# A change to a kernel

A Trainium2 kernel in raw Bass. Each change is traced through the code before it is run; then its result is given, and at the end why.

## The inputs

From the reference program:

~~~python
kernel_name = 'mk_xattn_ffn_d1_seqx_r4_0907f7'
~~~

The reference program's inputs, by name, type and shape:

~~~text
x: float32 [16, 112, 1024]
ctx_4096: float32 [16, 375, 1024]
L0_xattn_Wq: float32 [1024, 1024]
L0_xattn_Wk: float32 [1024, 256]
L0_xattn_Wv: float32 [1024, 256]
L0_xattn_Wo: float32 [1024, 1024]
L0_ffn_w1: float32 [3584, 1024]
L0_ffn_w1_scale: float32 [28, 8]
L0_ffn_w3: float32 [3584, 1024]
L0_ffn_w3_scale: float32 [28, 8]
L0_ffn_w2: float32 [1024, 3584]
L0_ffn_w2_scale: float32 [8, 28]
~~~

## The kernel

This version passes the check below. Parts that the changes do not touch are left out, as marked.

~~~python
def build_program(nc, x, ctx, wq, wk, wv, wo, w1, w1_scale, w3, w3_scale, w2, w2_scale, out):
    import concourse.bass as bass
    from concourse import mybir
    from contextlib import ExitStack
    f32, f32r = mybir.dt.float32, mybir.dt.float32r
    ALU, AX, ACT = mybir.AluOpType, mybir.AxisListType, mybir.ActivationFunctionType
    P = 128
    B, SQ, D = x.shape
    SK = ctx.shape[1]
    KV = wk.shape[1]
    HD = 32
    NKV = KV // HD
    J = D // KV
    NH = NKV * J
    R = P // HD
    NG = NKV // R
    KT = D // P
    TOK = B * SQ
    GB = 4
    GT = GB * SQ
    CK = 125
    NC = SK // CK
    SKP = SK + 1
# ... lines 24 to 34 left out
    FB = 512
    EPS = 1e-5
    SCALE = HD ** -0.5
    assert NC * CK == SK and MT * P == HALF and GT <= FB and TB <= FB
    q_scr = nc.dram_tensor("q_scratch", [B, 2, P, NG, J * SQ], f32).ap()
    k_scr = nc.dram_tensor("k_scratch", [2, 2, NG, P, SKP], f32).ap()
    a_scr = nc.dram_tensor("attn_scratch", [P, NG * J, TOK], f32).ap()
# ... lines 42 to 47 left out
    def sem(name):
        return top.enter_context(nc.semaphore(name))
    def split_product(pe, acc, lhs, rhs, first, last, onto=False):
        (lh, ll), (rh, rl) = lhs, rhs
        pe.matmul(acc, lh, rh, start=first, stop=False, skip_group_check=onto)
        pe.matmul(acc, lh, rl, start=False, stop=False, skip_group_check=onto)
        return pe.matmul(acc, ll, rh, start=False, stop=last, skip_group_check=onto)
    def to_lo(dst, src, hi):
        return nc.vector.tensor_tensor(dst, src, hi.bitcast(f32), ALU.subtract)
    def wait(eng, s, value):
        if not isinstance(value, int) or value > 0:
            eng.wait_ge(s, value)
    with top:
        ident = top.enter_context(nc.sbuf_tensor("ident", [P, P], f32))
        neghalf = top.enter_context(nc.sbuf_tensor("neghalf", [P, 1], f32))
        bank = [top.enter_context(nc.psum_tensor(f"bank{i}", [P, FB], f32)) for i in range(8)]
        hold = top.enter_context(nc.sbuf_tensor("hold", [1, 3], f32))
        consts = sem("consts")
        stash = top.enter_context(nc.sbuf_tensor("stash", [P, 12, D], f32))
        ctx_in = stash[0:CK, 0:2 * NC, :].rearrange("p (s c) n -> p s c n", s=2)
        wkv_raw = stash[:, 8:12, :].rearrange("p a (b n) -> p (a b) n", n=2 * KV)
        wo_raw = stash[:, 0:KT, :]
        attn_in, x_in = stash[:, 8:10, :].rearrange("p s (c q) -> p s c q", q=P), stash[:, 10:12, :]
        raw = stash[:, 0:2, :].rearrange("p a (c n) -> p (a c) n", n=DQ)
        raw2 = stash[:, 0:2, :].rearrange("p a (c n) -> p (a c) n", n=2 * BL)
        wT = stash[:, 2:6, :].rearrange("p (m r) (b n) -> p m r b n", m=2, n=P)
        S = stash[:, 6:8, :].rearrange("p a (c b n) -> p (a c) b n", c=2, n=P)
        hb = stash[:, 8:12, :].rearrange("p (e a) (c n) -> p e (a c) n", e=2, c=2)
        sc13 = top.enter_context(nc.sbuf_tensor("sc13", [P, 2, NI, 2], f32))
        sc2 = top.enter_context(nc.sbuf_tensor("sc2", [P, KT, NP], f32))
# ... lines 78 to 84 left out
        q_stored = [sem(f"q_stored{c}") for c in range(NG * J)]
# ... lines 86 to 91 left out
        def load_ctx(sp, n, slot):
            for c in range(NC):
                sp.dma_start(ctx_in[:, slot, c, :], ctx[bass.ds(n, 1), c * CK:(c + 1) * CK, :]
                             .rearrange("b k n -> k (b n)")).then_inc(c_loaded[slot], 16)
        def load_wo(sp):
            rows = wo.rearrange("(g r j d) n -> g j r d n", g=NG, r=R, j=J)
            for c in range(KT):
                for r in range(R):
                    sp.dma_start(wo_raw[r * HD:(r + 1) * HD, c, :], rows[c // J, c % J, r]
# ... lines 101 to 113 left out
        sc_in = stash[:, 2, 0:3 * NI * KT].rearrange("p (m n) -> p m n", m=3)
# ... lines 115 to 129 left out
        def queries():
            with ExitStack() as st:
                def sb(name, shape, dt=f32):
                    return st.enter_context(nc.sbuf_tensor("q_" + name, shape, dt))
                wraw = stash[:, 0:KT, :]
                w_h, w_l = sb("w_h", [P, KT, NG * J, P], f32r), sb("w_l", [P, KT, NG * J, P], f32r)
                xn = sb("xn", [SQ, GB, D])
                stats, aggr = sb("stats", [SQ, 2, 6]), sb("aggr", [SQ, 2, 2])
                veps, rstd = sb("veps", [SQ, 2]), sb("rstd", [SQ, 2])
                xT_h, xT_l = sb("xT_h", [P, 2, KT, GT], f32r), sb("xT_l", [P, 2, KT, GT], f32r)
                q_h, q_l = sb("q_h", [P, NG * J, GT], f32r), sb("q_l", [P, NG * J, GT], f32r)
                w_loaded = [sem(f"q_w_loaded{k}") for k in range(KT)] + [sem("q_w_rest_loaded")]
                w_hi, w_lo = sem("q_w_hi"), sem("q_w_lo")
# ... lines 143 to 147 left out
                NGRP, C = B // GB, NG * J
                assert C == 2 * GB
                def perm(a, g):
                    return a[:, :, g * J * P:(g + 1) * J * P].rearrange(
                        "p k (r j d) -> p k j r d", r=R, j=J)
                def wcols(a, k, g):
                    return a[:, k, g * J:(g + 1) * J, :].rearrange("p j (r d) -> p j r d", r=R)
                def xT_part(a, grp, n):
                    s, kh = n // 2, n % 2
                    return a[:, grp % 2, 4 * kh:4 * kh + 4, s * SQ:(s + 1) * SQ]
                def next_norm(grp, c):
                    t = GB * (grp + 1) + (c + 1) // 2
                    return t if c % 2 and t < B else None
                W_START = (), (), (0, 1), range(2, KT)
                with nc.Block() as block:
                    @block.sync
                    def _(sp):
# ... lines 165 to 169 left out
                        def load_w(g, k):
                            cols = slice(g * J * P, (g + 1) * J * P)
# ... lines 172 to 188 left out
                        for grp in range(NGRP):
                            for c in range(C):
                                sp.wait_ge(p_lo, C * grp + c + 1)
                                g, cols = c // J, slice(c % J * SQ, (c % J + 1) * SQ)
                                for hl, buf in enumerate((q_h, q_l)):
                                    sp.dma_start(
                                        q_scr[GB * grp:GB * (grp + 1), hl, :, g, cols].rearrange(
                                            "b p q -> p b q"),
                                        buf[:, c, :].bitcast(f32).rearrange("p (b q) -> p b q", q=SQ)
                                        ).then_inc(q_stored[c], 16)
                                t = GB * (grp + 2) + c // 2
                                if c % 2 and t < B:
                                    load_x(t)
                            if grp == 0:
                                sp.wait_ge(w_lo, KT * NG)
# ... lines 204 to 206 left out
                    def _(pool):
# ... lines 208 to 213 left out
                        for t in range(B):
                            pool.wait_ge(veps_done, t + 1)
                            wait(pool, xn_done, t - 1)
                            pool.tensor_tensor(rstd[:, t % 2:t % 2 + 1], veps[:, t % 2:t % 2 + 1],
                                               neghalf[0:SQ, :], ALU.pow).then_inc(rstd_done, 1)
                    @block.vector
                    def _(dve):
                        def statistics(t):
# ... lines 222 to 231 left out
                            nc.vector.tensor_scalar(veps[:, slot:slot + 1], aggr[:, slot, 1:2],
                                                    EPS, None, ALU.add).then_inc(veps_done, 1)
# ... lines 234 to 238 left out
                        def split_w(g, k):
                            dve.wait_ge(w_hi, KT * g + k + 1)
                            to_lo(wcols(w_l, k, g), perm(wraw, g)[:, k], wcols(w_h, k, g)
                                  ).then_inc(w_lo, 1)
                        def split_x(grp, n):
                            dve.wait_ge(xT_hi, 2 * GB * grp + n + 1)
                            to_lo(xT_part(xT_l, grp, n),
                                  bank[n % 2][:, 0:4 * SQ].rearrange("p (k q) -> p k q", k=4),
# ... lines 247 to 263 left out
                        for grp in range(NGRP):
                            for c in range(C):
# ... lines 266 to 268 left out
                                to_lo(q_l[:, c, :], bank[2 + c % 2][:, 0:GT], q_h[:, c, :]
# ... lines 270 to 273 left out
                                if next_norm(grp, c) is not None:
                                    normalise(next_norm(grp, c))
                                    if next_norm(grp, c) + 1 < B:
                                        statistics(next_norm(grp, c) + 1)
                    @block.scalar
                    def _(act):
# ... lines 280 to 286 left out
                        def split_x(grp, n):
# ... lines 288 to 290 left out
                            nc.scalar.activation(
                                xT_part(xT_h, grp, n),
                                bank[n % 2][:, 0:4 * SQ].rearrange("p (k q) -> p k q", k=4),
# ... lines 294 to 299 left out
                        for grp in range(NGRP):
                            for c in range(C):
# ... lines 302 to 305 left out
                                nc.scalar.activation(q_h[:, c, :], bank[2 + c % 2][:, 0:GT],
# ... lines 307 to 311 left out
                    def _(pe):
                        def transposes(grp, n):
# ... lines 314 to 316 left out
                            for k in range(4):
                                kk = 4 * kh + k
                                last = pe.transpose(bank[n % 2][:, k * SQ:(k + 1) * SQ],
                                                    xn[:, s, kk * P:(kk + 1) * P],
                                                    ident[0:SQ, 0:SQ])
# ... lines 322 to 325 left out
                        for grp in range(NGRP):
                            pe.wait_ge(xT_lo, 2 * GB * (grp + 1))
                            for c in range(C):
                                wait(pe, p_lo, C * grp + c - 1)
                                for k in range(KT):
                                    if grp == 0 and c % J == 0:
                                        pe.wait_ge(w_lo, KT * (c // J) + k + 1)
                                    last = split_product(
                                        pe, bank[2 + c % 2][:, 0:GT],
# ... lines 335 to 340 left out
        def attention():
            with ExitStack() as st:
                def sb(name, shape, dt=f32):
                    return st.enter_context(nc.sbuf_tensor("a_" + name, shape, dt))
                w_h, w_l = sb("w_h", [P, KT, 2 * KV], f32r), sb("w_l", [P, KT, 2 * KV], f32r)
                cT_h, cT_l = sb("cT_h", [P, 2, KT, SKP], f32r), sb("cT_l", [P, 2, KT, SKP], f32r)
                k_h, k_l = sb("k_h", [P, NG, SKP], f32r), sb("k_l", [P, NG, SKP], f32r)
                kst = sb("kst", [98, 2, NKV, SKP], f32r)
# ... lines 349 to 361 stand in the diff
                k_done, k_hi, k_lo = sem("a_k_done"), sem("a_k_hi"), sem("a_k_lo")
                v_done, v_out, v_moved = sem("a_v_done"), sem("a_v_out"), sem("a_v_moved")
                k_stored = sem("a_k_stored")
                kq_loaded = [[sem(f"a_kq_loaded{s}{g}") for g in range(NG)] for s in range(2)]
                s_done, max_done = sem("a_s_done"), sem("a_max_done")
# ... lines 367 to 370 left out
                sums_done, l_copied = sem("a_sums_done"), sem("a_l_copied")
                o_copied, l_inverted, o_scaled = sem("a_o_copied"), sem("a_l_inv"), sem("a_o_scaled")
                NT = 2 * NC
                NU = NG * NC * R
# ... lines 375 to 379 left out
                for m, counts in enumerate(KV_TILES):
                    assert sum(counts) == KT
# ... lines 382 to 385 left out
                    KV_OUT[at] = m
                HEADS, h0 = [], 0
                for s in range(STEPS):
                    n = 0 if s >= STEPS - 2 else 2 if s in (18, 24) else 1
                    HEADS.append(range(h0, h0 + n))
# ... lines 391 to 399 stand in the diff
                    return pj_bank[(m + par) % 2]
                def t_bank(par, n):
                    return pj_bank[(n + (n < NT - 1) + par) % 2]
                def nm_bank(par):
                    return pj_bank[1 - par]
                def accumulated(eng, pb, m):
                    if m < NG:
                        eng.wait_ge(k_lo, NG * pb + m + 1)
                    else:
                        wait(eng, v_out, NC * pb + m - NG + 1)
                def cT_part(cT, par, n):
                    c, kh = n // 2, n % 2
                    return cT[:, 1 - par, 4 * kh:4 * kh + 4, c * CK:(c + 1) * CK]
                def w_tiles(b, n):
                    return () if not first(b) else (n,) if n < NT - 1 else range(n, KT)
                def each(eng, body):
# ... lines 416 to 420 left out
                    with eng.Fori(1, B // 2 - 2) as i:
                        body(i, 0, True, True, True, True)
                        body(i, 1, True, True, True, True)
                    body(B // 2 - 2, 0, True, True, True, True)
                    body(B // 2 - 2, 1, False, True, True, True)
                    body(B // 2 - 1, 0, False, False, True, True)
                    body(B // 2 - 1, 1, False, False, False, True)
                with nc.Block() as block:
                    @block.sync
                    def _(sp):
                        def store(b, g):
                            sp.wait_ge(o_scaled, NG * b + g + 1)
                            sp.dma_start(a_scr[:, g * J:(g + 1) * J, bass.ds(b * SQ, SQ)],
                                         o[:, g, :].rearrange("p (j q) -> p j q", j=J)
                                         ).then_inc(o_stored[g], 16)
                        def body(i, par, trans, proj, score, attn):
                            b = 2 * i + par
                            pb = b + 2
                            if attn:
                                sp.wait_ge(nm_lo, b + 1)
                                for row, src in ((96, nm_h), (97, nm_l)):
# ... lines 442 to 449 stand in the diff
                            if isinstance(b, int) and b == B - 2:
                                sp.wait_ge(t_done, NT * B)
                                sp.wait_ge(v_moved, B)
                                load_wo(sp)
                            if isinstance(b, int) and b == -2:
                                for stored in q_stored:
                                    sp.wait_ge(stored, 32 * (B // GB))
                            if proj:
                                sp.wait_ge(k_lo, NG * (pb + 1))
                                for hl, buf in enumerate((k_h, k_l)):
                                    sp.dma_start(k_scr[par, hl].rearrange("g p n -> p g n"),
                                                 buf[:, :, :].bitcast(f32)).then_inc(k_stored, 16)
# ... lines 462 to 468 stand in the diff
                            pb = b + 2
                            wait(sp, st_done, NU * b + NC * R * (g + 1))
                            heads = slice(g * R, (g + 1) * R)
                            for m, (khl, qhl) in enumerate(((0, 0), (1, 0), (0, 1))):
                                rows = slice(m * HD, (m + 1) * HD)
                                sp.dma_start(kst[rows, par, heads, :].bitcast(f32),
                                             k_scr[par, khl, g].rearrange("(r d) n -> d r n", r=R)
                                             ).then_inc(kq_loaded[par][g], 16)
                                sp.dma_start(qst[rows, par, heads, :].bitcast(f32),
                                             q_scr[bass.ds(pb, 1), qhl, :, g].rearrange(
# ... lines 479 to 485 stand in the diff
                    @block.gpsimd
                    def _(pool):
                        pool.memset(ones[:], 1.0).then_inc(ready, 1)
                        pool.wait_ge(ready, 1)
                        pool.memset(kst[96:98, :, :, :].bitcast(f32).rearrange("p s g n -> p (s g n)"), 1.0
                                    ).then_inc(ready, 1)
                        pool.wait_ge(ready, 2)
                        for cT in (cT_h, cT_l):
# ... lines 494 to 507 stand in the diff
                            pool.wait_ge(o_copied, n + 1)
                            pool.wait_ge(l_inverted, J * (n + 1))
                            pool.tensor_tensor(o[:, g, :], o[:, g, :], l[:, g, :], ALU.mult
                                               ).then_inc(o_scaled, 1)
# ... lines 512 to 525 stand in the diff
                        def invert(b, g, j):
                            dve.wait_ge(l_copied, NG * b + g + 1)
                            part = l[:, g, j * SQ:(j + 1) * SQ]
                            nc.vector.reciprocal(part, part).then_inc(l_inverted, 1)
                        def body(i, par, trans, proj, score, attn):
                            b = 2 * i + par
                            sb_, pb, tb = b + 1, b + 2, b + 3
                            for s in range(STEPS):
                                if attn and s == 0:
                                    dve.wait_ge(nmT_done, b + 1)
                                    wait(dve, nm_loaded[1 - par], 32 * (i + par))
                                    nc.vector.tensor_copy(nm_h[:], nm_bank(par)[0:NH, 0:SQ]
                                                          ).then_inc(nm_hi, 1)
                                    dve.wait_ge(nm_hi, b + 1)
                                    to_lo(nm_l[:], nm_bank(par)[0:NH, 0:SQ], nm_h[:]
                                          ).then_inc(nm_lo, 1)
                                if score:
# ... lines 543 to 549 stand in the diff
                                    m = KV_OUT[s]
                                    if m < NG:
                                        dve.wait_ge(k_hi, NG * pb + m + 1)
                                        to_lo(k_l[:, m, :], kv_bank(par, m)[:, 0:SKP], k_h[:, m, :]
                                              ).then_inc(k_lo, 1)
                                    else:
                                        c = m - NG
                                        dve.wait_ge(v_done, NC * pb + c + 1)
                                        if c == 0:
                                            wait(dve, v_moved, pb)
                                        nc.vector.tensor_copy(vnew[:, c, :],
                                                              kv_bank(par, m)[0:CK, 0:KV]
                                                              ).then_inc(v_out, 1)
                                if trans and s in T_STEP:
                                    n = T_STEP[s]
                                    dve.wait_ge(t_hi, NT * tb + n + 1)
                                    to_lo(cT_part(cT_l, par, n), t_bank(par, n)[:, 0:4 * CK].rearrange(
                                        "p (k n) -> p k n", k=4), cT_part(cT_h, par, n)
                                        ).then_inc(t_lo, 1)
                                    for k in w_tiles(b, n):
                                        dve.wait_ge(w_hi, k + 1)
                                        to_lo(w_l[:, k, :], wkv_raw[:, k, :], w_h[:, k, :]
                                              ).then_inc(w_lo, 1)
                                if score and s == 10:
                                    dve.wait_ge(v_out, NC * (sb_ + 1))
# ... lines 575 to 589 stand in the diff
                        def copy_out(b, g):
                            act.wait_ge(pv_done, NC * (NG * b + g + 1))
                            wait(act, o_stored[g], 16 * b)
                            nc.scalar.activation(o[:, g, :], o_bank[:, 0:J * SQ], ACT.Copy
                                                 ).then_inc(o_copied, 1)
                        def copy_sums(b, g):
                            act.wait_ge(sums_done, NG * b + g + 1)
                            wait(act, o_scaled, NG * (b - 1) + g + 1)
                            nc.scalar.activation(l[:, g, :], l_bank[:, 0:J * SQ], ACT.Copy
                                                 ).then_inc(l_copied, 1)
                        def body(i, par, trans, proj, score, attn):
                            b = 2 * i + par
                            pb, tb = b + 2, b + 3
                            for s in range(STEPS):
                                if proj and s in KV_OUT and KV_OUT[s] < NG:
# ... lines 605 to 608 left out
                                    nc.scalar.activation(k_h[:, g, :], kv_bank(par, g)[:, 0:SKP], ACT.Copy
                                                         ).then_inc(k_hi, 1)
                                if trans and s in T_STEP:
                                    n = T_STEP[s]
                                    act.wait_ge(t_done, NT * tb + n + 1)
                                    if n == 0:
                                        wait(act, v_done, NC * pb)
                                    nc.scalar.activation(cT_part(cT_h, par, n),
                                                         t_bank(par, n)[:, 0:4 * CK].rearrange(
                                                             "p (k n) -> p k n", k=4), ACT.Copy
                                                         ).then_inc(t_hi, 1)
# ... lines 620 to 631 stand in the diff
                                    act.wait_ge(st_done, NU * b + u + 1)
                                    if isinstance(b, int) and b == 0 and u == 0:
                                        for stored in q_stored:
                                            act.wait_ge(stored, 32 * (B // GB))
                                    if r == 0:
                                        wait(act, pv_done, NC * (NG * b + g - 1) + c + 1)
                                        if c != 1:
                                            wait(act, all_added if c == 2 else two_added, NG * b + g)
                                    nc.scalar.activation(pr[0:CK, r, c, :],
                                                         st_bank[u % 3][0:CK, 0:J * SQ], ACT.Exp,
                                                         scale=SCALE).then_inc(exp_done, 1)
# ... lines 643 to 658 stand in the diff
                            sb_, pb, tb = b + 1, b + 2, b + 3
                            for s in range(STEPS):
                                for h in HEADS[s] if score else ():
                                    g, j = h // J, h % J
# ... lines 663 to 670 stand in the diff
                                if attn and s == 0:
                                    pe.wait_ge(max_done, NH * (b + 1))
                                    done = NC * (b + 2)
                                    pe.wait_ge(v_out, min(done, NC * B) if isinstance(done, int)
                                               else done)
                                    pe.transpose(nm_bank(par)[0:NH, 0:SQ], nm[:, par, :],
                                                 ident[0:SQ, 0:SQ]).then_inc(nmT_done, 1)
                                if trans and s in T_STEP:
                                    n = T_STEP[s]
                                    c, kh = n // 2, n % 2
                                    if n == 0:
                                        pe.wait_ge(c_loaded[1 - par], 16 * NC * (i + 2 + par))
                                    if n == NT - 1:
                                        pe.wait_ge(t_lo, NT * tb + n)
                                    elif n == 0 and attn:
                                        pe.wait_ge(nm_lo, b + 1)
                                    elif proj:
# ... lines 688 to 690 left out
                                    for k in range(4):
                                        kk = 4 * kh + k
                                        last = pe.transpose(t_bank(par, n)[:, k * CK:(k + 1) * CK],
                                                            ctx_in[:, 1 - par, c, kk * P:(kk + 1) * P],
                                                            ident[0:CK, 0:CK])
                                    last.then_inc(t_done, 1)
                                if proj and s in KV_AT:
                                    m, ks = KV_AT[s]
                                    if m == 0 and ks[0] == 0:
                                        if isinstance(b, int) and b == -2:
                                            pe.wait_ge(w_lo, KT)
                                            pe.wait_ge(ready, 4)
                                        pe.wait_ge(t_lo, NT * (pb + 1))
                                    elif ks[0] == 0:
                                        if trans:
                                            pe.wait_ge(t_lo, NT * tb + m)
                                        elif m == 1:
# ... lines 708 to 710 left out
                                    for k in ks:
                                        if m < NG:
                                            part = slice(m * P, (m + 1) * P)
                                            last = split_product(
                                                pe, kv_bank(par, m)[:, 0:SKP],
# ... lines 716 to 718 left out
                                        else:
                                            keys = slice((m - NG) * CK, (m - NG + 1) * CK)
                                            last = split_product(
                                                pe, kv_bank(par, m)[0:CK, 0:KV],
# ... lines 723 to 727 left out
                                if attn and 0 <= s - U0 < NU:
                                    u = s - U0
                                    g, c, r = u // (NC * R), u // R % NC, u % R
                                    if u == 0:
                                        pe.wait_ge(nm_loaded[par], 32 * (i + 1))
                                    wait(pe, exp_done, NU * b + u - 2)
                                    pe.matmul(st_bank[u % 3][0:CK, 0:J * SQ],
# ... lines 735 to 747 stand in the diff
                                        for r in range(R):
                                            h = (g * R + r) * HD
                                            last = pe.matmul(
                                                o_bank[r * HD:(r + 1) * HD, 0:J * SQ],
# ... lines 752 to 758 stand in the diff
                C = NG * J
                def sb(name, shape, dt=f32):
                    return st.enter_context(nc.sbuf_tensor(f"m_{name}", shape, dt))
                def s_(name):
                    return sem(f"m_{name}")
                w_h, w_l = sb("w_h", [P, C, D], f32r), sb("w_l", [P, C, D], f32r)
                a_h, a_l = sb("a_h", [P, 2, C, P], f32r), sb("a_l", [P, 2, C, P], f32r)
                yb, xn = sb("yb", [P, 2, D]), sb("xn", [P, 2, KT, P])
                xs = sb("xs", [P, 2, KT, P])
                stats, aggr = sb("stats", [P, 2, 6]), sb("aggr", [P, 2])
                veps, rstd = sb("veps", [P, 1]), sb("rstd", [P, 1])
                w_hi, w_lo = s_("w_hi"), s_("w_lo")
# ... lines 771 to 775 left out
                o_bank, t_bank = bank[0:2], bank[2:4]
                with nc.Block() as block:
                    @block.sync
                    def _(sp):
                        for stored in o_stored:
                            sp.wait_ge(stored, 16 * B)
                        load_tile(sp, 1)
                        sp.wait_ge(w_lo, C)
# ... lines 784 to 812 left out
                    def _(act):
# ... lines 814 to 829 left out
                        act.wait_ge(wo_loaded, 16 * R * C)
# ... lines 831 to 843 left out
                    def _(dve):
# ... lines 845 to 848 left out
                        def residual_norm(t):
# ... lines 850 to 852 left out
                            for n in range(2):
                                cols = slice(n * FB, (n + 1) * FB)
                                dve.wait_ge(o_done, 2 * t + n + 1)
                                nc.vector.tensor_tensor(yb[:, slot, cols], o_bank[n][:, :],
                                                        x_in[:, slot, cols], ALU.add
# ... lines 858 to 866 left out
                            nc.vector.tensor_scalar(veps[:], aggr[:, 1:2], EPS, None, ALU.add
# ... lines 868 to 876 left out
                        for c in range(C):
                            dve.wait_ge(w_hi, c + 1)
                            to_lo(w_l[:, c, :], wo_raw[:, c, :], w_h[:, c, :]).then_inc(w_lo, 1)
                        split_attention(1)
                        for stored in o_stored:
                            dve.wait_ge(stored, 16 * B)
                        residual_norm(0)
                        for t in range(1, NT_TOK):
# ... lines 885 to 887 left out
                            ahead.vector(t, t_out, w_lo)
                    @block.tensor
                    def _(pe):
                        def product(slot, n, c):
                            cols = slice(n * FB, (n + 1) * FB)
                            return split_product(
                                pe, o_bank[n][:, :], (a_h[:, slot, c, :], a_l[:, slot, c, :]),
# ... lines 895 to 911 left out
                        for c in range(C):
                            pe.wait_ge(w_lo, c + 1)
# ... lines 914 to 921 left out
        def ffn(xT):
            with ExitStack() as st:
                def sb(name, shape, dt=f32):
                    return st.enter_context(nc.sbuf_tensor("g_" + name, shape, dt))
                def s_(name):
                    return sem("g_" + name)
                WH, WL = sb("WH", [P, 7, KH, P], f32r), sb("WL", [P, 7, KH, P], f32r)
                t1 = sb("t1", [P, KH, TB])
# ... lines 930 to 933 left out
                w_hi, w_lo, x_hi, x_lo = s_("w_hi"), s_("w_lo"), s_("x_hi"), s_("x_lo")
# ... lines 935 to 939 left out
                A_, B_, C_, D_ = ([bank[j], bank[j + 4]] for j in range(4))
# ... lines 941 to 968 left out
                def act_scale_raw(mi, s):
                    p, m = mi // 2, mi % 2
                    nc.scalar.wait_ge(raw_loaded, 64 * (mi + 1))
                    for a in range(2):
                        part = raw[:, 4 * a:4 * a + 4, s * P:(s + 1) * P]
                        nc.scalar.activation(part, part, ACT.Copy,
                                             scale=sc13[:, m, 2 * p + a, s:s + 1]
# ... lines 976 to 997 left out
                def dve_sums(mi):
# ... lines 999 to 1004 left out
                    wait(nc.vector, w_lo, 7 * mi)
                    nc.vector.tensor_tensor(s1, a21, a22, ALU.add).then_inc(S_made, 1)
# ... lines 1007 to 1011 left out
                def dve_split_w(mi, i):
                    nc.vector.wait_ge(w_hi, 7 * mi + i + 1)
                    to_lo(WL[:, i, :, :], w_source(mi, i), WH[:, i, :, :]).then_inc(w_lo, 1)
# ... lines 1015 to 1028 left out
                class Ahead:
# ... lines 1030 to 1044 left out
                    def vector(t, turned, wo_split):
                        if t == 7:
                            nc.vector.wait_ge(wo_split, NG * J)
# ... lines 1048 to 1064 left out
                XH, XL = sb("XH", [P, 7, KH, TB], f32r), sb("XL", [P, 7, KH, TB], f32r)
                su, Sh = sb("su", [P, 3, TB]), sb("Sh", [P, 4, TB])
# ... lines 1067 to 1074 left out
                unit = stash[:, 0:8, :].rearrange("p a (c n) -> p (a c) n", n=FB)
                BC = 4
                NC_B = -(-NP // BC)
                V = unit[:, BC:BC + MT, :]
# ... lines 1079 to 1125 left out
                def down_sync(sp):
                    of = out.rearrange("b q n -> (b q) n")
                    def store(i, t):
                        r, c = FINAL[i]
                        sp.wait_ge(out_, MT * sorted(FINAL).index(i) + t + 1)
                        for at, n, tok in rows(r, t):
                            sp.dma_start(of[tok:tok + n, c * FB:(c + 1) * FB],
                                         part(r, c, t)[at:at + n, :]).then_inc(y_stored, 16)
                    for n in range(N):
# ... lines 1135 to 1145 left out
                        if n and (n - 1) // MT in FINAL:
                            store((n - 1) // MT, (n - 1) % MT)
                    store(6, MT - 1)
# ... lines 1149 to 1191 left out
                def down_vector():
                    def out_tile(n):
                        i, t = n // MT, n % MT
                        acc, v = bank[n % 8][:, :], V[:, t, :]
                        nc.vector.wait_ge(done, n + 1)
                        def into(r, c, src):
                            return nc.vector.tensor_tensor(part(r, c, t), src, part(r, c, t), ALU.add)
                        if i == 0:
                            nc.vector.wait_ge(d_y_loaded[0][t], 32 * len(rows(0, t)))
                            nc.vector.tensor_copy(v, acc).then_inc(v_done, 1)
                            into(0, 0, acc).then_inc(c_done, 1)
                        elif i == 1:
                            nc.vector.tensor_tensor(v, acc, v, ALU.add).then_inc(v_done, 1)
                            nc.vector.wait_ge(v_done, n + 1)
                            into(0, 1, v).then_inc(c_done, 1)
                        elif i == 3:
                            nc.vector.wait_ge(d_y_loaded[1][t], 32 * len(rows(1, t)))
                            nc.vector.tensor_tensor(v, acc, v, ALU.add).then_inc(v_done, 1)
# ... lines 1210 to 1212 left out
                        elif i == 4:
                            into(0, 1, acc)
                            into(1, 1, acc).then_inc(out_, 1)
                        else:
                            into(*FINAL[i], acc).then_inc(out_, 1)
# ... lines 1218 to 1225 left out
                def down_tensor(pe):
                    for n in range(N):
# ... lines 1228 to 1232 left out
                        elif n == 4:
                            pe.wait_ge(h_done, 4 * (2 * NP - 1) + 1)
                            pe.wait_ge(summed, 5 * 2 * NM)
                        elif n >= 8:
# ... lines 1237 to 1241 left out
                        for p in range(NP):
# ... lines 1243 to 1245 left out
                            last = split_product(
                                pe, bank[n % 8][:, :], (AH[:, n % 2, p, :], AL[:, n % 2, p, :]),
# ... lines 1248 to 1250 left out
                            elif t == MT - 1:
                                last.then_inc(freed, 1)
                with nc.Block() as block:
                    @block.sync
                    def _(sp):
# ... lines 1256 to 1258 left out
                        def load_wT(mi):
                            if mi >= NM + 2:
                                sp.wait_ge(w_lo, 7 * (mi - 1))
                                sp.wait_ge(S_made, 4 * (mi - 1))
                            else:
                                sp.wait_ge(w_lo, 7 * (mi - 1))
# ... lines 1265 to 1300 left out
                        for mi in range(2 * NM):
# ... lines 1302 to 1314 left out
                            if mi == 2 * NM - 1:
# ... lines 1316 to 1319 left out
                                sp.wait_ge(w_lo, 7 * 2 * NM)
# ... lines 1321 to 1342 left out
                    def _(pool):
                        def hidden_sums(P_):
# ... lines 1345 to 1347 left out
                            pool.tensor_tensor(Sh[:, 0, :], h[:, H12, :], h[:, H22, :], ALU.add
# ... lines 1349 to 1379 left out
                    def _(act):
                        def scale_raw2(p):
                            act.wait_ge(raw2_loaded, 64 * (p + 1))
                            for d in range(KT):
                                part = raw2[:, 4 * d:4 * d + 4, :]
                                nc.scalar.activation(part, part, ACT.Copy,
                                                     scale=sc2[:, d, p:p + 1]
# ... lines 1387 to 1442 left out
                    def _(dve):
# ... lines 1444 to 1457 left out
                        def add(mi, slot, acc, other):
                            nc.vector.tensor_tensor(su[:, slot, :], acc[mi % 2][:, 0:TB],
                                                    su[:, other, :], ALU.add).then_inc(summed, 1)
# ... lines 1461 to 1472 left out
                        for mi in range(2 * NM):
                            P_, up, nxt = mi // 2, mi % 2 == 1, mi + 1 < 2 * NM
                            for i in range(7):
# ... lines 1476 to 1478 left out
                                if i == 1:
# ... lines 1480 to 1484 left out
                                    add(mi, 1, B_, 0)
                                elif i == 2:
                                    dve.wait_ge(summed, 5 * mi + 1)
                                    add(mi, 2, D_, 1)
                                elif i == 3:
                                    dve.wait_ge(summed, 5 * mi + 2)
                                    add(mi, 0, C_, 2)
                                elif i == 4 and up:
# ... lines 1493 to 1519 left out
                    def _(pe):
                        for mi in range(2 * NM):
                            g, P_, m = mi // NM, mi // 2, mi % 2
                            for i in range(7):
                                pe.wait_ge(w_lo, 7 * mi + i + 1)
# ... lines 1525 to 1548 left out
        with nc.sbuf_tensor("xT", [P, KT, HALF], f32) as xT:
# ... lines 1550 to 1569 left out
~~~

## The check

Each version is built for the chip and then run in the instruction-level simulator with its race detector on. The run must end, and the outputs must be finite and agree with the reference within bounds. A version can fail by a data race, a semaphore race, a deadlock, NaN or inf, wrong values, a read of memory that it has not written, or a refusal by the build. The simulator fills memory that was never written with NaN and refuses most reads of bytes that still belong to an earlier tile.

## Change 1, to the kernel above

~~~diff
--- before.py
+++ after.py
@@ -349,13 +349,16 @@
                 qst = sb("qst", [98, 2, NKV, J * SQ], f32r)
                 vnew = stash[0:CK, 2 * NC, 0:NC * KV].rearrange("p (c n) -> p c n", c=NC)
                 v = stash[0:CK, 8:10, 0:NC * KV].rearrange("p s (c n) -> p s c n", c=NC)
-                pr, prsum = sb("pr", [P, R, NC, J * SQ]), sb("prsum", [CK, R, J * SQ])
+                pr = sb("pr", [P, R, NC, J * SQ])
+                prsum = (sb("prsum", [CK, R, J * SQ]),
+                         stash[0:CK, 10:12, :].rearrange("p a n -> p (a n)")[:, 0:R * J * SQ]
+                         .rearrange("p (r n) -> p r n", r=R))
                 o, l = sb("o", [P, NG, J * SQ]), sb("l", [P, NG, J * SQ])
                 nm = sb("nm", [SQ, 2, NH])
                 nm_h, nm_l = sb("nm_h", [NH, SQ], f32r), sb("nm_l", [NH, SQ], f32r)
                 ones = sb("ones", [CK, HD])
                 s_bank, st_bank, pj_bank = bank[0:2], bank[2:4] + bank[7:8], bank[4:6]
-                o_bank = l_bank = bank[6]
+                o_bank, l_bank = bank[6], bank[1]
                 w_hi, w_lo = sem("a_w_hi"), sem("a_w_lo")
                 ready = sem("a_consts")
                 t_done, t_hi, t_lo = sem("a_t_done"), sem("a_t_hi"), sem("a_t_lo")
@@ -391,9 +394,14 @@
                     h0 += n
                 assert h0 == NH
                 PV = {U0 + R * NC * (g + 1) + 1: g for g in range(NG)}
-                SUMS = {2: (1, 1), 22: (0, 0)}
-                INV = {25: (0, 0), 27: (0, 1), 28: (0, 2), 31: (0, 3),
-                       5: (1, 0), 8: (1, 1), 11: (1, 2), 14: (1, 3)}
+                SUMS = {19: (1, 1), 31: (0, 0)}
+                assert set(SUMS) == set(PV)
+                HEAD_AFTER_SUMS = HEADS[19][-1] + 1
+                assert HEAD_AFTER_SUMS == 21
+                INV = {5: (0, 0), 8: (0, 1), 11: (0, 2), 14: (0, 3),
+                       22: (1, 0), 23: (1, 1), 25: (1, 2), 27: (1, 3)}
+                def head_bank(h):
+                    return s_bank[(h + (h >= HEAD_AFTER_SUMS)) % 2]
                 def first(b):
                     return isinstance(b, int) and b == -3
                 def kv_bank(par, m):
@@ -442,8 +450,8 @@
                                     sp.dma_start(qst[row:row + 1, par, :, :].bitcast(f32).rearrange(
                                         "o g (j q) -> o (g j) q", j=J), src[:, :].bitcast(f32)
                                         ).then_inc(nm_loaded[par], 16)
-                            if attn and not (isinstance(b, int) and b == 0):
-                                store(b - 1, 0)
+                            if attn and not (isinstance(b, int) and b < 2):
+                                store(b - 2, 1)
                             if not isinstance(b, int) or -2 <= b < B - 4:
                                 sp.wait_ge(t_done, NT * (b + 3))
                                 load_ctx(sp, b + 4, par)
@@ -462,7 +470,7 @@
                                 sp.wait_ge(k_stored, 32 * (pb + 1))
                                 load_stacks(i, par, b, 0)
                             if attn and not (isinstance(b, int) and b == 0):
-                                store(b - 1, 1)
+                                store(b - 1, 0)
                             if proj:
                                 load_stacks(i, par, b, 1)
                         def load_stacks(i, par, b, g):
@@ -479,7 +487,9 @@
                                                  "b (r d) n -> d (b r) n", r=R)
                                              ).then_inc(kq_loaded[par][g], 16)
                         each(sp, body)
+                        store(B - 2, 1)
                         sp.wait_ge(pv_done, NC * NG * (B - 1))
+                        sp.wait_ge(sums_done, NG * B)
                         load_tile(sp, 0)
                         store(B - 1, 0)
                         store(B - 1, 1)
@@ -494,14 +504,17 @@
                             pool.memset(cT[:, :, :, SK:SKP].bitcast(f32), 0.0).then_inc(ready, 1)
                         def add(b, g, last):
                             n = NG * b + g
+                            acc = prsum[g][0:CK, :, :]
                             pool.wait_ge(exp_done, R * (NC * n + 2 + last))
                             if last:
                                 pool.wait_ge(two_added, n + 1)
-                                pool.tensor_tensor(prsum[:], prsum[:], pr[0:CK, :, 2, :], ALU.add
+                                pool.tensor_tensor(acc, acc, pr[0:CK, :, 2, :], ALU.add
                                                    ).then_inc(all_added, 1)
                             else:
-                                wait(pool, sums_done, n)
-                                pool.tensor_tensor(prsum[:], pr[0:CK, :, 0, :], pr[0:CK, :, 1, :],
+                                wait(pool, sums_done, n - 1)
+                                if isinstance(b, int) and b == 0 and g == 1:
+                                    pool.wait_ge(w_lo, KT)
+                                pool.tensor_tensor(acc, pr[0:CK, :, 0, :], pr[0:CK, :, 1, :],
                                                    ALU.add).then_inc(two_added, 1)
                         def scale(b, g):
                             n = NG * b + g
@@ -512,14 +525,17 @@
                         def body(i, par, trans, proj, score, attn):
                             b = 2 * i + par
                             if attn:
+                                later = not (isinstance(b, int) and b == 0)
                                 add(b, 0, 0)
-                                if not (isinstance(b, int) and b == 0):
-                                    scale(b - 1, 1)
+                                if later:
+                                    scale(b - 1, 0)
                                 add(b, 0, 1)
                                 add(b, 1, 0)
+                                if later:
+                                    scale(b - 1, 1)
                                 add(b, 1, 1)
-                                scale(b, 0)
                         each(pool, body)
+                        scale(B - 1, 0)
                         scale(B - 1, 1)
                     @block.vector
                     def _(dve):
@@ -543,7 +559,7 @@
                                     for h in HEADS[s]:
                                         dve.wait_ge(s_done, NH * sb_ + h + 1)
                                         nc.vector.tensor_reduce(nm[:, 1 - par, h:h + 1],
-                                                                s_bank[h % 2][0:SQ, 0:SK], AX.X,
+                                                                head_bank(h)[0:SQ, 0:SK], AX.X,
                                                                 ALU.max, negate=True
                                                                 ).then_inc(max_done, 1)
                                 if proj and s in KV_OUT:
@@ -575,15 +591,12 @@
                                     wait(dve, pv_done, NC * NG * b)
                                     nc.vector.tensor_copy(v[:, 1 - par, :, :], vnew[:, :, :]
                                                           ).then_inc(v_moved, 1)
-                                if attn and s in INV:
-                                    g, j = INV[s]
-                                    if g == 0:
-                                        invert(b, 0, j)
-                                    elif not (isinstance(b, int) and b == 0):
-                                        invert(b - 1, 1, j)
+                                if attn and s in INV and not (isinstance(b, int) and b == 0):
+                                    invert(b - 1, *INV[s])
                         each(dve, body)
-                        for j in range(J):
-                            invert(B - 1, 1, j)
+                        for g in range(NG):
+                            for j in range(J):
+                                invert(B - 1, g, j)
                     @block.scalar
                     def _(act):
                         act.wait_ge(wkv_loaded, 32)
@@ -620,12 +633,11 @@
                                     for k in w_tiles(b, n):
                                         nc.scalar.activation(w_h[:, k, :], wkv_raw[:, k, :], ACT.Copy
                                                              ).then_inc(w_hi, 1)
-                                if attn and s == 1 and not (isinstance(b, int) and b == 0):
+                                if attn and s == 0 and not (isinstance(b, int) and b == 0):
+                                    copy_sums(b - 1, 0)
                                     copy_out(b - 1, 1)
-                                if attn and s - 1 in SUMS:
-                                    g, back = SUMS[s - 1]
-                                    if not (isinstance(b, int) and b < back):
-                                        copy_sums(b - back, g)
+                                if attn and s == 20 and not (isinstance(b, int) and b == 0):
+                                    copy_sums(b - 1, 1)
                                 if attn and 0 <= s - U0 < NU:
                                     u = s - U0
                                     g, c, r = u // (NC * R), u // R % NC, u % R
@@ -643,16 +655,16 @@
                                 if attn and s == 20:
                                     copy_out(b, 0)
                         each(act, body)
+                        copy_sums(B - 1, 0)
                         copy_out(B - 1, 1)
                         copy_sums(B - 1, 1)
                     @block.tensor
                     def _(pe):
                         def sums(b, g):
                             pe.wait_ge(all_added, NG * b + g + 1)
-                            pe.wait_ge(o_copied, NG * b + g + 1)
                             for r in range(R):
                                 last = pe.matmul(l_bank[r * HD:(r + 1) * HD, 0:J * SQ], ones[:, :],
-                                                 prsum[:, r, :], start=True, stop=True)
+                                                 prsum[g][0:CK, r, :], start=True, stop=True)
                             last.then_inc(sums_done, 1)
                         def body(i, par, trans, proj, score, attn):
                             b = 2 * i + par
@@ -663,8 +675,12 @@
                                     if h % (NH // NG) == 0:
                                         pe.wait_ge(kq_loaded[1 - par][h * NG // NH],
                                                    96 * (i + par + 1))
-                                    wait(pe, max_done, NH * sb_ + h - 1)
-                                    pe.matmul(s_bank[h % 2][0:SQ, 0:SKP],
+                                    wait(pe, max_done, NH * sb_ + h - (h != HEAD_AFTER_SUMS))
+                                    if attn and h == 1:
+                                        wait(pe, l_copied, NG * b - 1)
+                                    if attn and h == HEAD_AFTER_SUMS + 1:
+                                        wait(pe, l_copied, NG * b)
+                                    pe.matmul(head_bank(h)[0:SQ, 0:SKP],
                                               qst[0:96, 1 - par, g, j * SQ:(j + 1) * SQ],
                                               kst[0:96, 1 - par, g, :], start=True, stop=True
                                               ).then_inc(s_done, 1)
@@ -735,13 +751,9 @@
                                               kst[0:98, par, g * R + r, c * CK:(c + 1) * CK],
                                               qst[0:98, par, g * R + r, :], start=True, stop=True
                                               ).then_inc(st_done, 1)
-                                if attn and s in SUMS:
-                                    g, back = SUMS[s]
-                                    if not (isinstance(b, int) and b < back):
-                                        sums(b - back, g)
                                 if attn and s in PV:
                                     g = PV[s]
-                                    wait(pe, l_copied, NG * b + g)
+                                    wait(pe, o_copied, NG * b + g)
                                     pe.wait_ge(v_moved, b + 1)
                                     for c in range(NC):
                                         pe.wait_ge(exp_done, NU * b + R * (NC * g + c + 1))
@@ -752,7 +764,15 @@
                                                 v[:, par, c, h:h + HD], pr[0:CK, r, c, :],
                                                 start=c == 0, stop=c == NC - 1)
                                         last.then_inc(pv_done, 1)
+                                    sg, back = SUMS[s]
+                                    if not (isinstance(b, int) and b < back):
+                                        if score:
+                                            pe.wait_ge(max_done, NH * sb_ + (20 if sg else NH - 1))
+                                        else:
+                                            pe.wait_ge(max_done, NH * (b + 1))
+                                        sums(b - back, sg)
                         each(pe, body)
+                        pe.wait_ge(l_copied, NG * B - 1)
                         sums(B - 1, 1)
         def mixing(xT, ahead):
             with ExitStack() as st:
~~~

### Trace

1. The diff in order.
 - `prsum` becomes a pair, the second in `stash[0:CK, 10:12, :]`; `l_bank` moves from `bank[6]` to `bank[1]`, which is also `s_bank[1]`.
 - `SUMS`, `INV`, `HEAD_AFTER_SUMS` and `head_bank` give new steps and a new PSUM bank per head.
 - SP: stores become `store(b - 2, 1)` and `store(b - 1, 0)`, with tail waits added.
 - Pool: `add` uses `prsum[g]` and waits `sums_done, n - 1`; the `scale` calls move later.
 - DVE: reduces read `head_bank(h)`; inversions lag one batch.
 - ACT: `copy_sums` and `copy_out` move to s = 0 and s = 20.
 - PE: the `max_done` wait changes, two `l_copied` waits are added in the head loop and one before the tail's `sums(B-1, 1)`, and sums run after PV.

2. Constants. `wo_raw` fits 8 rows of `stash`, and the asserts fix the rest. `HEADS[19][-1] + 1 == 21` agrees with one head a step and two at s = 18 (18, 19). `set(SUMS) == set(PV)` gives U0+R·NC+1 = 19 and U0+2·R·NC+1 = 31, so R·NC = 12 and, with R = 128/32 = 4, NC = 3, U0 = 6, NU = 24. With two heads at 18 and 24 and none in the last two steps, NH = STEPS. The PV steps reach 31, so STEPS is at least 32. With J = 4, R = 4 and NG = 2, NH = 32: head 20 at s = 19, head 21 at s = 20, 25 and 26 at s = 24, head 31 at s = 29.

3. Is the new `prsum[1]` memory free? `wkv_raw` is `stash[:, 8:12, :]`. Its readers are the `w_h` copy on ACT and the `w_lo` split on DVE, which follows `w_hi`. Pool's `pool.wait_ge(w_lo, KT)` before the first `g == 1` add closes this. `v` is rows 8 and 9, `vnew` row 6 and `ctx_in` rows 0 to 5: disjoint. At the end x_in takes rows 10 and 11; `sp.wait_ge(sums_done, NG * B)` stands before `load_tile(sp, 0)`. The body of `load_tile` is left out.

4. Reuse of `prsum[g]`: group n reuses the buffer of n-2. `wait(pool, sums_done, n - 1)` means sums 0..n-2 are done. The sums order is n = 0 (b=0, s=31), 1 (b=1, s=19), 2 (b=1, s=31), which is monotone. The read-back in `last` waits `two_added, n + 1`. No fault.

5. Could the new order deadlock? At body b, s = 0, ACT's `copy_out(b-1, 1)` needs `o_stored[1]` at 16(b-1), so `store(b-2, 1)`, which SP issues in body b after `nm_lo, b + 1`. That needs DVE and PE at s = 0 only, and neither waits there on ACT's s = 0 work. The store needs `scale(b-2, 1)`, in pool body b-1, whose inversions are at DVE s ≤ 27 of b-1. ACT's `copy_out(b, 0)` at s = 20 needs `store(b-1, 0)`, after `load_stacks(…, 0)` (st_done by PE s = 17) and `scale(b-1, 0)` (inversions by DVE s = 14). In the tail, `sums(B-1, 1)` waits `l_copied` at 2B-1, met by `copy_sums(B-1, 0)`. No cycle appears in the printed lines.

6. Sums against heads in bank 1. At s = 19 heads 0..20 are issued; head 20 is in bank 0 and head 19 in bank 1. `NH * sb_ + 20` means heads 0..19 are reduced, so bank 1 is quiet. At s = 31 head 30 is in (30+1)%2 = 1 and head 31 in 32%2 = 0; `NH - 1` = 31 covers heads 0..30. So sums are safe. Afterwards head 22 is (23)%2 = 1 and waits `l_copied, NG * b`, which covers `copy_sums(b-1, 1)`, n = 2b-1. Head 1 waits `NG * b - 1`, covering n = 2b-2. Both close.

7. Heads against heads. The PE wait is `max_done` ≥ 32·sb_ + h - (h != 21).
 - Head 20 is in bank 0, and head 21 is also in bank 0: (21+1)%2. Its wait is 21, so head 20 is reduced. Closed.
 - Head 23 is in bank 0 after 21; its wait is 22, covering head 21. Closed.
 - Head 0 of the next batch: `head_bank(0)` is `s_bank[0]`. Its last user is head 31, in `s_bank[(31 + 1) % 2]` = `s_bank[0]`. Head 0 waits 32·sb_ - 1, which covers heads 0..30 of the previous batch only. Before the change head 31 lay in bank 1, so -1 sufficed; now it is one short.

8. Does something else order head 31's reduce before head 0's matmul? Take the passage from body B-3 (trans False, proj, score, attn) to body B-2 at s = 0. PE waits after issuing head 31 at s = 29:
 - `exp_done`, from ACT, whose exps wait on PE and pool;
 - at s = 31, `o_copied` (ACT s = 20) and `v_moved, b + 1` (DVE s = 10);
 - `all_added`, from pool, reaching DVE only through inversions at s ≤ 14;
 - `max_done, NH * sb_ + NH - 1`, head 30 only;
 - then in body B-2, `kq_loaded[1 - par][0]`, whose DMA waits `st_done` and `k_stored`, hence `k_lo` of the two k tiles, far before s = 29.
 `pe.wait_ge(max_done, NH * (b + 1))` for the nm transpose would cover it, but it stands after the head loop of s = 0, so head 0 is already issued. Without trans there is no `t_lo` wait from late transposes; a value tile's opening wait concerns earlier tiles. The steps of `KV_AT` and `T_STEP` are left out, so in trans bodies a late `t_lo` wait might cover some transitions. From b = -1 to 0 there is not even a PV or sums wait.

9. Consequence: DVE's `tensor_reduce` of `head_bank(31)` reads bank 0 on partitions 0:SQ, while PE's next head writes bank 0 on the same partitions. The Trainium skill's PSUM page says engines on one bank and quadrant must be separated by semaphores and that a collision is an error, not a stall. In practice the reduce would mostly finish early, so the values could come out right, but the access is unordered.

10. Remaining places: `l` reuse is held by `wait(act, o_scaled, …)`. `o_bank` is now alone in bank 6, and PV waits `o_copied, NG * b + g`, covering the previous group. `pe` waits before `sums(B-1, 1)`: bank 1 was last read by `copy_sums(B-1, 0)`, covered.

11. Weighing: buffers, counts and liveness hold. The one fault is head 0 meeting head 31 in `bank[0]` with a `max_done` wait that is one too small, first possible at the b = -1 to b = 0 passage and, by the printed lines, open at B-3 to B-2. A race report is forecast; the chance of a pass rests on an unseen wait ordering both.

Verdict before the run: it fails with a data race (chance of passing: 10 in 100).

### Result

The version failed with a data race.

~~~text
PsumBankConflict: PSUM bank conflict (core 0): PE WRITE(bank0) and the earlier DVE READ(bank0) both use PSUM bank 0, partitions 0-31, and nothing orders them: the earlier instruction is DVE instruction #243 and engine PE is only synchronized with DVE instructions through #242.
Prior Instruction I-2580 : DVE TensorReduce wait:S[a_s_done]>=32 out=[dt.float32@a_nm_set+31:[[64, 112], [1, 1]]] in=[dt.float32@bank0_set:[[512, 112], [1, 375]]] op=AluOpType.max axis=AxisListType.X negate=True  update:S[a_max_done]++1
Current Instruction I-4938 :  PE Matmult wait:S[a_max_done]>=31 out=[dt.float32@bank0_set:[[512, 112], [1, 376]]] in=[dt.float32r@a_kst_set+3008:[[6016, 96], [1, 376]], dt.float32r@a_qst_set+3584:[[7168, 96], [1, 112]]] start_tensor_calc=True stop_tensor_calc=True tile_size=(128, 128) tile_position=(0, 0)  update:S[a_s_done]++1
~~~

## Trying a fix

Step 7 found this. The earlier DVE read, behind `a_s_done` >= 32, is batch 0's head 31; the PE write waits `a_max_done` >= 31, which is 32·1 + 0 - 1 for batch 1's head 0. Reduce #243 needs a count of 32.

~~~diff
--- before.py
+++ after.py
@@ -676,5 +676,5 @@
                                         pe.wait_ge(kq_loaded[1 - par][h * NG // NH],
                                                    96 * (i + par + 1))
-                                    wait(pe, max_done, NH * sb_ + h - (h != HEAD_AFTER_SUMS))
+                                    wait(pe, max_done, NH * sb_ + h - (h not in (0, HEAD_AFTER_SUMS)))
                                     if attn and h == 1:
                                         wait(pe, l_copied, NG * b - 1)
~~~

Head 0 now waits for all NH * sb_ earlier reduces, head 31 included; at sb_ = 0 the wait is skipped. DVE reaches head 31's reduce at s = 29 from PE work already issued, so no cycle appears. Other adjacent heads alternate banks, and head 21 already waits exactly. In the last body, without heads, `o_copied` at s = 31 follows `copy_sums(b - 1, 1)` on ACT and keeps bank 1 ordered. Left-out lines keep some risk. Chance of passing: 88 in 100.

The patched version passed the check.

The pass confirms that with a count of `NH * sb_` before head 0 no race is reported; the patched version was not run on a chip. The patch cures the fault and adds no more order than the shared bank needs. It gives up only the overlap of head 31's reduce with the next head 0's matmul, and keeps the whole change. The printed lines show no other place to mend.

## Why change 1 failed

The rule is in the code: a head's matmul must wait until the reduce of the last head in the same bank has finished. Before the change `s_bank[h % 2]` put head 31 in bank 1. Head 30, the last in bank 0, was covered by the -1.

A chip is exposed as well. The Trainium skill's PSUM page says that a matmul write overlapping a VectorE read on one bank and quadrant raises `PSUM_COLLISION` and can spoil the read.

The trace in hindsight. The forecast was right. Step 7 decided it, by asking who last used head 0's bank across the batch boundary; step 8 then looked for another order and found none in the printed lines.

The message settles step 8's doubt for the passage from b = -1 to b = 0: the left-out `KV_AT` and `T_STEP` steps do not order the two accesses there. The passage from B-3 to B-2, which step 8 worked through, was not shown by the failing run. Step 9's "the reduce would mostly finish early" is a guess about timing. Step 3 left `load_tile` unseen; the patched version's pass supports that closure in the simulator only.

To carry over. When a change shifts which of several reused buffers or PSUM banks an item uses partway through a loop, recompute the reuse distance both at the shift and where the last item meets the first of the next trip, and check each wait count against it.
